# A change to a kernel

A Trainium2 kernel in raw Bass. Each change is traced through the code before it is run; then its result is given, and at the end why.

## The inputs

From the reference program:

~~~python
kernel_name = 'mk_seq_postln_d1_jaxref_r4_4b3da6'
~~~

The reference program's inputs, by name, type and shape:

~~~text
L0_attn_x: float32 [8, 512, 256]
L0_attn_Wq: float32 [256, 256]
L0_attn_bq: float32 [256]
L0_attn_Wk: float32 [256, 256]
L0_attn_bk: float32 [256]
L0_attn_Wv: float32 [256, 256]
L0_attn_bv: float32 [256]
L0_attn_Wg: float32 [256, 256]
L0_attn_bg: float32 [256]
L0_attn_Wo: float32 [256, 256]
L0_attn_bo: float32 [256]
L0_ffn_gate_w: float32 [16, 256]
L0_ffn_w1: float32 [16, 256, 128]
L0_ffn_w2: float32 [16, 128, 256]
L0_ffn_w3: float32 [16, 256, 128]
L0_ffn_ws1: float32 [256, 256]
L0_ffn_ws2: float32 [256, 256]
L0_ffn_ws3: float32 [256, 256]
~~~

## The kernel

This version passes the check below. Parts that the changes do not touch are left out, as marked.

~~~python
from contextlib import ExitStack
import concourse.bass as bass
from concourse import mybir
F32 = mybir.dt.float32
HI = mybir.dt.float16
LO = mybir.dt.bfloat16
U32 = mybir.dt.uint32
I32 = mybir.dt.int32
ALU = mybir.AluOpType
ACT = mybir.ActivationFunctionType
AX_X = mybir.AxisListType.X
P = 128
PLAN_STEPS = 8
LN_EPS = 1e-5
HDIM = 16
GROUPS = 4
TOP_GROUPS = 2
TOP_K = 4
TAKEN = -1.0
FILLER = -2.0
GATING_STEPS = 15
SLOT_STEPS = 3
def attention_and_experts(nc: bass.Bass, x, Wq, bq, Wk, bk, Wv, bv, Wg, bg, Wo, bo,
                          gate_w, w1, w2, w3, ws1, ws2, ws3, plan_consts, out):
    NB, S, D = x.shape
    KC = D // P
    TT = S // P
    E, _, INTER = w1.shape
    SHARED = ws1.shape[1] // INTER
    NCH = SHARED + E
    PAIRS = NCH // 2
    WAVES = 2
    WB = NB // WAVES
    WT = WB * TT
    NPAIR = WT * TOP_K // 2 + E
    PAIR = 2 * P
    MOST = WB * S // PAIR
    REGION = (MOST + 1) * PAIR
    SPARE = NPAIR - WT * TOP_K // 2
    SLOTS = E * REGION + SPARE * PAIR
    RING = 4
    GROUPS_OF_PAIRS = NPAIR // RING
    EARLY = WB - 1
    PLAN_GROUPS = 7
    FILL_ROWS = 512
    FILLS = SPARE * PAIR // FILL_ROWS
    FILLED = 16 * (FILLS + E)
    assert (P, KC, TT, E, INTER, SHARED) == (128, 2, 4, 16, 128, 2) and NPAIR == RING * GROUPS_OF_PAIRS
    assert NB == 8 and WAVES == 2 and PAIRS == 9 and S == 512 and GROUPS_OF_PAIRS == 2 * WB + 4
    assert SPARE * PAIR == FILLS * FILL_ROWS and FILLS == 8
    W13 = 2 * KC * INTER
    WCOLS = W13 + D
    EG = E // GROUPS
    xs_dram = [nc.dram_tensor(f"expert_in{w}", (SLOTS, D), F32, kind="Internal").ap() for w in range(WAVES)]
    ys_dram = [nc.dram_tensor(f"expert_out{w}", (NPAIR * PAIR, D), F32, kind="Internal").ap() for w in range(WAVES)]
    with ExitStack() as ctx:
        def sb(name, shape, dt=F32):
            return ctx.enter_context(nc.sbuf_tensor(name, shape, dt))
        def bank(name):
            return ctx.enter_context(nc.psum_tensor(name, [P, 512], F32))
        def sem(name):
            return ctx.enter_context(nc.semaphore(name))
        x_all = sb("x_all", [P, NB, TT, D])
        x_in = sb("x_in", [P, TT, D])
        x1_sb = sb("x1_sb", [P, TT, D])
        xT_hi = sb("xT_hi", [P, KC, NB, S], HI)
        xT_lo = sb("xT_lo", [P, KC, NB, S], LO)
        wa_hi = sb("wa_hi", [P, KC, 4 * D], HI)
        wa_lo = sb("wa_lo", [P, KC, 4 * D], LO)
        wo_sb = sb("wo_sb", [P, KC, D])
        we_hi = sb("we_hi", [P, NCH, WCOLS], HI)
        we_lo = sb("we_lo", [P, NCH, WCOLS], LO)
        stage = sb("stage", [P, 2, WCOLS])
        wa_stage = sb("wa_stage", [P, KC, 4 * D])
        wa_flat = wa_stage[:, :, :].rearrange("p c n -> p (c n)")
        zeros = wa_flat[:, 0:FILL_ROWS * D // P]
        end_zeros = wa_flat[:, 0:PAIR * D // P].rearrange("p (t d) -> p t d", d=D)
        ident = sb("ident", [P, P])
# ... lines 79 to 111 left out
        g_sel = sb("g_sel", [P, TT, GROUPS])
        masked = sb("masked", [P, TT, E + 8 - TOP_K])
        top8 = sb("top8", [P, TT, 8])
        marked = sb("marked", [P, TT, E + 8 - TOP_K])
        sel_all = sb("sel_all", [P, NB, TT, E], HI)
        c_all = sb("c_all", [P, NB, TT, E])
# ... lines 118 to 120 left out
        starts = plan_sb[:, P + E * E:P + E * E + MOST]
        pair_no = plan_sb[:, P + E * E + MOST:P + E * E + MOST + NPAIR]
        region_start = plan_sb[:, P + E * E + MOST + NPAIR:]
        before = sb("before", [P, P], HI)
        ones = sb("ones", [P, P], HI)
        prefix = sb("prefix", [P, TT, E])
        next_slot = sb("next_slot", [P, E])
        total = sb("total", [P, E])
        work = stage[:, :, :].rearrange("p s n -> p (s n)")
        n_pairs = sb("n_pairs", [P, E])
        pairs_end = sb("pairs_end", [P, E])
        region_left = sb("region_left", [P, E])
        first_pair = sb("first_pair", [P, E])
        closer = sb("closer", [P, WAVES, E])
        slot_of = sb("slot_of", [P, NB, TT, E])
        slot8 = sb("slot8", [P, NB, TT, 8])
        slots = sb("slots", [P, NB, TT, TOP_K], U32)
        result_of = sb("result_of", [P, NB, TT, TOP_K], U32)
        c_of_slot = sb("c_of_slot", [P, NB * TT, TOP_K])
        pair_expert_f = sb("pair_expert_f", [1, NPAIR])
        pair_row_f = sb("pair_row_f", [1, NPAIR])
        pair_chunk = sb("pair_chunk", [1, WAVES * NPAIR, 1], I32)
        pair_row = sb("pair_row", [1, WAVES * NPAIR, 1], I32)
        fill_row = sb("fill_row", [1, WAVES * E, 1], I32)
        a_hi = [sb(f"a_hi{i}", [P, S], HI) for i in range(2)]
        a_lo = [sb(f"a_lo{i}", [P, S], LO) for i in range(2)]
        xsT_hi = [sb(f"xsT_hi{i}", [P, KC, 2 * P], HI) for i in range(2)]
        xsT_lo = [sb(f"xsT_lo{i}", [P, KC, 2 * P], LO) for i in range(2)]
        xs = [kv[:, r, :].rearrange("p (t d) -> p t d", t=2) for r in range(RING)]
        flat = "p c n -> p (c n)"
        ys = [buf[:, :, :].rearrange(flat)[:, i * 2 * D:(i + 1) * 2 * D].rearrange("p (t d) -> p t d", t=2)
              for buf in (k_min, q_exp) for i in range(2)]
        y_got = [buf[:, :, :].rearrange(flat).rearrange("p (k d) -> p k d", k=TOP_K) for buf in (q_fm, gate)]
        y_got += [wa_flat[:, i * TOP_K * D:(i + 1) * TOP_K * D].rearrange("p (k d) -> p k d", k=TOP_K)
                  for i in range(2)]
        o_sb = gated[:, :, :].rearrange(flat).rearrange("p (t d) -> p t d", t=TT)
        a_hi += [wa_hi[:, 0, i * S:(i + 1) * S] for i in range(2)]
        a_lo += [wa_lo[:, 0, i * S:(i + 1) * S] for i in range(2)]
        aT_hi = [wa_hi[:, 1, i * PAIR:(i + 1) * PAIR] for i in range(2)]
        aT_lo = [wa_lo[:, 1, i * PAIR:(i + 1) * PAIR] for i in range(2)]
        s_act = x_in[:, :, :].rearrange(flat)[:, 0:S]
        a_act = x_in[:, :, :].rearrange(flat)[:, S:2 * S]
        s_pair, a_pair = x1_sb[:, 0, :], x1_sb[:, 1, :]
        h_banks = [[bank("h1_even"), bank("h3_even")], [bank("h1_odd"), bank("h3_odd")]]
        kv_bank = h_banks[0]
        qg_bank = h_banks[1]
        y_bank = [bank("y0"), bank("y1")]
        t_bank = [bank("t0"), bank("t1")]
        last_count_bank = h_banks[0][1]
        x_loaded, wa_loaded, small_loaded = sem("x_loaded"), sem("wa_loaded"), sem("small_loaded")
        stage_loaded, out_stored = sem("stage_loaded"), sem("out_stored")
        zeros_ready = sem("zeros_ready")
        zero_filled = [sem(f"zero_filled{w}") for w in range(WAVES)]
        fill_rows_ready, rows_ready = sem("fill_rows_ready"), sem("rows_ready")
        prefixed, slots_step = sem("prefixed"), sem("slots_step")
        dispatched = [sem(f"dispatched{b}") for b in range(NB)]
        xs_loaded = [sem(f"xs_loaded{r}") for r in range(RING)]
        ys_stored = [sem(f"ys_stored{r}") for r in range(RING)]
        y_gathered = [sem(f"y_gathered{i}") for i in range(RING)]
        const_step, const_ready = sem("const_step"), sem("const_ready")
        wa_hi_ready, wa_lo_ready = sem("wa_hi_ready"), sem("wa_lo_ready")
        gw_transposed, gw_hi_ready, gw_lo_ready = sem("gw_transposed"), sem("gw_hi_ready"), sem("gw_lo_ready")
        we_hi_ready, we_lo_ready = sem("we_hi_ready"), sem("we_lo_ready")
        x_transposed, xt_hi_ready, xt_lo_ready = sem("x_transposed"), sem("xt_hi_ready"), sem("xt_lo_ready")
        kv_projected, kv_biased = sem("kv_projected"), sem("kv_biased")
        k_min_ready, k_exp_ready, k_ready = sem("k_min_ready"), sem("k_exp_ready"), sem("k_ready")
        q_projected = sem("q_projected")
        q_exp_ready, q_ready = sem("q_exp_ready"), sem("q_ready")
        g_projected, gate_ready = sem("g_projected"), sem("gate_ready")
        kv_summed, kv_heads_ready = sem("kv_summed"), sem("kv_heads_ready")
        attended, gated_ready = sem("attended"), sem("gated_ready")
        wo_projected, x_biased, residual_ready = sem("wo_projected"), sem("x_biased"), sem("residual_ready")
        bn_ready, mv_ready, var_eps_ready, rstd_ready = sem("bn_ready"), sem("mv_ready"), sem("var_eps_ready"), sem("rstd_ready")
        x1_ready, x1_transposed, x1_kept = sem("x1_ready"), sem("x1_transposed"), sem("x1_kept")
        x1t_hi_ready, x1t_lo_ready = sem("x1t_hi_ready"), sem("x1t_lo_ready")
        logits_ready, gating_step, r_exp_ready = sem("logits_ready"), sem("gating_step"), sem("r_exp_ready")
        c_ready, counted, plan_step = sem("c_ready"), sem("counted"), sem("plan_step")
        count_consts_ready, slots_ready = sem("count_consts_ready"), sem("slots_ready")
        result_step, results_ready = sem("result_step"), sem("results_ready")
        experts_ready, c_of_slot_ready, weight_step = sem("experts_ready"), sem("c_of_slot_ready"), sem("weight_step")
        xs_transposed, xst_hi_ready, xst_lo_ready = sem("xs_transposed"), sem("xst_hi_ready"), sem("xst_lo_ready")
        h_ready, pair_silu_ready, pair_a_ready = sem("h_ready"), sem("pair_silu_ready"), sem("pair_a_ready")
        at_hi_ready, at_lo_ready = sem("at_hi_ready"), sem("at_lo_ready")
        ys_ready, ys_copied, combined = sem("ys_ready"), sem("ys_copied"), sem("combined")
        h1_ready, h3_ready, silu_ready = sem("h1_ready"), sem("h3_ready"), sem("silu_ready")
        a_ready, a_hi_ready, a_lo_ready = sem("a_ready"), sem("a_hi_ready"), sem("a_lo_ready")
        down_done, shared_added = sem("down_done"), sem("shared_added")
        out_ready = sem("out_ready")
        def stage_sources(m):
            if isinstance(m, int) and m == 0:
                return [(ws1[:, s * INTER:(s + 1) * INTER], ws3[:, s * INTER:(s + 1) * INTER],
                         ws2[s * INTER:(s + 1) * INTER, :]) for s in range(SHARED)]
            return [(w1[2 * m - 2 + s], w3[2 * m - 2 + s], w2[2 * m - 2 + s]) for s in range(2)]
        def late(i, n):
            return not isinstance(i, int) or i >= n
        block = ctx.enter_context(nc.Block())
        @block.sync
        def _(sp):
            def load_x(b):
                sp.dma_start(x_in[:, :, :], x[b].rearrange("(t p) d -> p t d", p=P)).then_inc(x_loaded, 16)
            def load_stage(m):
                for s, (a1, a3, a2) in enumerate(stage_sources(m)):
                    for k, src in enumerate((a1, a3)):
                        dst = stage[:, s, 0:W13].rearrange("p (c k i) -> p c k i", c=KC, k=2)[:, :, k, :]
                        sp.dma_start(dst,
                                     src.rearrange("(c p) i -> p c i", p=P)).then_inc(stage_loaded, 16)
                    sp.dma_start(stage[:, s, W13:], a2).then_inc(stage_loaded, 16)
            load_x(0)
            for k, w in enumerate((Wk, Wv, Wq, Wg)):
                sp.dma_start(wa_stage[:, :, k * D:(k + 1) * D],
                             w.rearrange("(c p) n -> p c n", p=P)).then_inc(wa_loaded, 16)
            sp.dma_start(b_kv[:, 0:D], bk.partition_broadcast(P)).then_inc(small_loaded, 16)
            sp.dma_start(b_kv[:, D:], bv.partition_broadcast(P)).then_inc(small_loaded, 16)
            sp.dma_start(b_o[:, :], bo.partition_broadcast(P)).then_inc(small_loaded, 16)
# ... lines 235 to 237 left out
            load_stage(0)
            spare = [x_[E * REGION:, :].rearrange("(n p r) d -> n p (r d)", p=P, r=FILL_ROWS // P) for x_ in xs_dram]
            def rows_of(dram, row):
                return dram[bass.ds(row, PAIR), :].rearrange("(t p) d -> p t d", p=P)
            def fill_spare(i):
                w = i // FILLS
                sp.dma_start(spare[w][i % FILLS], zeros).then_inc(zero_filled[w], 16)
            def fill_ends(w):
                sp.wait_ge(fill_rows_ready, w + 1)
                with sp.Fori(E * w, E * (w + 1)) as i:
                    row = sp.value_load(fill_row[0:1, i, :], min_val=0, max_val=SLOTS - PAIR)
                    sp.dma_start(rows_of(xs_dram[w], row), end_zeros).then_inc(zero_filled[w], 16)
            def next_x(b):
                sp.wait_ge(x_biased, b)
                load_x(b)
            def next_stage(m):
                sp.wait_ge(we_lo_ready, m)
                load_stage(m)
            next_x(1)
            next_stage(1)
            sp.wait_ge(zeros_ready, 1)
            next_x(2)
            next_x(3)
            next_stage(2)
            for b in range(2, 5):
                next_stage(2 * b - 1)
                for i in range(4 * (b - 2), 4 * (b - 1)):
                    fill_spare(i)
                next_x(b + 2)
                next_stage(2 * b)
            next_x(NB - 1)
            for i in range(12, WAVES * FILLS):
                fill_spare(i)
            def load_xs(w, p, r, first=False):
                row = sp.value_load(pair_row[0:1, NPAIR * w + p, :], min_val=0, max_val=SLOTS - PAIR)
                if not first:
                    sp.wait_ge(xs_transposed, NPAIR * w + p - RING + 1)
                sp.dma_start(xs[r][:, :, :], rows_of(xs_dram[w], row)).then_inc(xs_loaded[r], 16)
            def store_ys(w, p, r):
                sp.wait_ge(ys_copied, NPAIR * w + p + 1)
                sp.dma_start(ys_dram[w].rearrange("(g t p) d -> g p t d", t=2, p=P)[p], ys[r][:, :, :]).then_inc(ys_stored[r], 16)
            def store_out(b):
                sp.wait_ge(out_ready, b + 1)
                sp.dma_start(out[b].rearrange("(t p) d -> p t d", p=P), o_sb[:, :, :]).then_inc(out_stored, 16)
            def group(w, q, first=False):
                for r in range(RING):
                    load_xs(w, RING * (q + 1) + r, r)
                    if r > 0:
                        store_ys(w, RING * q + r - 1, r - 1)
                    elif not first:
                        store_ys(w, RING * q - 1, RING - 1)
            last = GROUPS_OF_PAIRS - 1
            fill_ends(0)
            sp.wait_ge(rows_ready, 1)
            for b in range(WB):
                sp.wait_ge(dispatched[b], 16 * TT * TOP_K)
            sp.wait_ge(zero_filled[0], FILLED)
            sp.wait_ge(kv_summed, NB)
            for r in range(RING):
                load_xs(0, r, r, first=True)
            group(0, 0, first=True)
            with sp.Fori(0, 3) as q2:
                group(0, 2 * q2 + 1)
                group(0, 2 * q2 + 2)
            fill_ends(1)
            with sp.Fori(3, (last - 1) // 2) as q2:
                group(0, 2 * q2 + 1)
                group(0, 2 * q2 + 2)
            sp.wait_ge(rows_ready, 2)
            for b in range(WB, NB):
                sp.wait_ge(dispatched[b], 16 * TT * TOP_K)
            sp.wait_ge(zero_filled[1], FILLED)
            for r in range(RING):
                load_xs(1, r, r)
                store_ys(0, RING * last + r - 1, (r - 1) % RING)
            load_xs(1, RING, 0)
            store_ys(0, RING * last + RING - 1, RING - 1)
            for r in range(1, RING):
                load_xs(1, RING + r, r)
                store_ys(1, r - 1, r - 1)
            with sp.Fori(1, 3) as q2:
                group(1, 2 * q2 - 1)
                group(1, 2 * q2)
            with sp.Fori(1, WB) as b:
                store_out(b - 1)
                group(1, 2 * b + 3)
                group(1, 2 * b + 4)
            for r in range(-1, RING):
                store_ys(1, RING * last + r, r % RING)
            with sp.Fori(WB - 1, NB) as b:
                store_out(b)
            sp.wait_ge(out_stored, 16 * NB)
        @block.gpsimd
        def _(pool):
            pool.memset(ident[:, :], 0.0).then_inc(const_step, 1)
            pool.memset(head_mask[:, :, :], 1.0).then_inc(const_step, 1)
            pool.memset(earlier[:, :, :, :], 1.0).then_inc(const_step, 1)
            pool.memset(minus_half[:, :], -0.5).then_inc(const_ready, 1)
            pool.memset(eps[:, :], LN_EPS).then_inc(const_ready, 1)
            pool.memset(masked[:, :, E:], FILLER).then_inc(const_ready, 1)
            pool.wait_ge(const_step, 3)
            pool.affine_select(out=ident[:, :], in_=ident[:, :], compare_op=ALU.not_equal, fill=1.0,
                               base=0, pattern=[[-1, P]], channel_multiplier=1).then_inc(const_ready, 1)
            pool.affine_select(out=earlier[:, :, :, :], in_=earlier[:, :, :, :], compare_op=ALU.is_ge, fill=0.0,
                               base=-1, pattern=[[0, TT], [1, GROUPS], [-1, GROUPS]],
                               channel_multiplier=0).then_inc(const_ready, 1)
            heads = head_mask[:, :, :].rearrange("p c (h e) -> p c h e", e=HDIM)
            pool.affine_select(out=heads, in_=heads, compare_op=ALU.is_ge, fill=0.0, base=0,
                               pattern=[[0, KC], [-HDIM, P // HDIM], [0, HDIM]],
                               channel_multiplier=1).then_inc(const_step, 1)
            pool.wait_ge(const_step, 4)
            pool.affine_select(out=heads, in_=heads, compare_op=ALU.is_ge, fill=0.0, base=HDIM - 1,
                               pattern=[[0, KC], [HDIM, P // HDIM], [0, HDIM]],
                               channel_multiplier=-1).then_inc(const_ready, 1)
            pool.wait_ge(const_ready, 6)
            pool.wait_ge(small_loaded, 16 * 8)
            def rstd_of(ln):
                pool.wait_ge(mv_ready, ln + 1)
                pool.tensor_tensor(var_eps[:, :], mv[:, :, 1], eps[:, :], ALU.add).then_inc(var_eps_ready, 1)
                pool.wait_ge(var_eps_ready, ln + 1)
                pool.tensor_tensor(rstd[:, :], var_eps[:, :], minus_half[:, :], ALU.pow).then_inc(rstd_ready, 1)
            def split_lo(m):
                pool.wait_ge(we_hi_ready, m + 1)
                for s in range(2):
                    c = 2 * m + s
                    last = pool.tensor_tensor(we_lo[:, c, :], stage[:, s, :], we_hi[:, c, :], ALU.subtract)
                last.then_inc(we_lo_ready, 1)
            def x_plus_bias(b):
                pool.wait_ge(x_transposed, KC * (b + 1))
                for t in range(TT):
                    last = pool.tensor_tensor(x_all[:, b, t, :], x_in[:, t, :], b_o[:, :], ALU.add)
                last.then_inc(x_biased, 1)
            def dispatch(b, tiles):
                w = b // WB
                if tiles[0] == 0:
                    pool.wait_ge(slots_ready, b + 1)
                    pool.wait_ge(x1_kept, b + 1)
                for t in tiles:
                    for j in range(TOP_K):
                        pool.indirect_dma_start(xs_dram[w], bass.IndirectOffsetOnAxis(ap=slots[:, b, t, j:j + 1], axis=0),
                                                x_all[:, b, t, :], None).then_inc(dispatched[b], 16)
            def gather(k):
                w, i = k // WT, k % RING
                b, t = k // TT, k % TT
                if k >= RING:
                    pool.wait_ge(combined, TOP_K * (k - RING + 1))
                for j in range(TOP_K):
                    pool.indirect_dma_start(y_got[i][:, j, :], None, ys_dram[w],
                                            bass.IndirectOffsetOnAxis(ap=result_of[:, b, t, j:j + 1], axis=0)
                                            ).then_inc(y_gathered[i], 16)
            x_plus_bias(0)
            split_lo(0)
            x_plus_bias(1)
            rstd_of(0)
            x_plus_bias(2)
            split_lo(1)
            for b in range(2, 5):
                split_lo(2 * b - 2)
                x_plus_bias(b + 1)
                if b >= 3:
                    dispatch(b - 3, range(0, 2))
                rstd_of(b - 1)
                split_lo(2 * b - 1)
                if b >= 3:
                    dispatch(b - 3, range(2, TT))
            split_lo(PAIRS - 1)
            x_plus_bias(6)
            for b in range(5, NB + 1):
                dispatch(b - 3, range(0, 2))
                rstd_of(b - 1)
                dispatch(b - 3, range(2, TT))
            dispatch(NB - 2, range(TT))
            dispatch(NB - 1, range(TT))
            pool.wait_ge(attended, KC * NB)
            pool.wait_ge(gated_ready, KC * NB)
            pool.wait_ge(zero_filled[1], FILLED)
            for w in range(WAVES):
                pool.wait_ge(results_ready, w + 1)
                for r in range(RING):
                    pool.wait_ge(ys_stored[r], 16 * GROUPS_OF_PAIRS * (w + 1))
                for b in range(WB * w, WB * (w + 1)):
                    for t in range(TT):
                        gather(TT * b + t)
                        if b > 0 and t == (1 if w == 0 else TT - 1):
                            rstd_of(NB + b - 1)
            rstd_of(2 * NB - 1)
        @block.scalar
        def _(act):
            act.dma_start(b_q[:, :], bq.rearrange("(c p) -> p c", p=P), allow_slow_non_contiguous=True).then_inc(small_loaded, 16)
            act.dma_start(b_g[:, :], bg.rearrange("(c p) -> p c", p=P), allow_slow_non_contiguous=True).then_inc(small_loaded, 16)
            def xt_hi(b):
                for c in range(KC):
                    act.wait_ge(x_transposed, KC * b + c + 1)
                    act.activation(xT_hi[:, c, b, :], t_bank[c][:, :], ACT.Copy).then_inc(xt_hi_ready, 1)
            def x1t_hi(b):
                for c in range(KC):
                    act.wait_ge(x1_transposed, KC * b + c + 1)
                    act.activation(xT_hi[:, c, b, :], t_bank[c][:, :], ACT.Copy).then_inc(x1t_hi_ready, 1)
            def keep_x1(b):
                act.wait_ge(x1_ready, b + 1)
                act.activation(x_all[:, b, :, :], x1_sb[:, :, :], ACT.Copy).then_inc(x1_kept, 1)
            def split_hi(m):
                act.wait_ge(stage_loaded, 16 * 6 * (m + 1))
                act.activation(we_hi[:, 2 * m, :], stage[:, 0, :], ACT.Copy)
                act.activation(we_hi[:, 2 * m + 1, :], stage[:, 1, :], ACT.Copy).then_inc(we_hi_ready, 1)
            def routing_exp(b):
                act.wait_ge(gating_step, GATING_STEPS * b + 2)
                act.activation(r_exp[:, :, :], r_sub[:, :, :], ACT.Exp).then_inc(r_exp_ready, 1)
            def batch(b, prev, prev2, nxt, early=None, mid=None):
                if prev2:
                    routing_exp(b - 2)
                if early is not None:
                    split_hi(early)
                if nxt:
                    xt_hi(b + 1)
                act.wait_ge(small_loaded, 16 * 8)
                def q_parts(c):
                    act.wait_ge(q_projected, KC * b + c + 1)
                    if prev:
                        act.wait_ge(attended, KC * b)
                    act.activation(q_fm[:, c, :], qg_bank[c][:, :], ACT.Relu, bias=b_q[:, c:c + 1])
                    if prev:
                        act.wait_ge(q_ready, KC * b)
                    act.activation(q_exp[:, c, :], qg_bank[c][:, :], ACT.Exp, bias=b_q[:, c:c + 1]).then_inc(q_exp_ready, 1)
# ... lines 462 to 465 left out
                if prev:
                    x1t_hi(b - 1)
                if mid is not None:
                    split_hi(mid)
                if prev:
# ... lines 471 to 492 left out
            def shared(g):
                act.wait_ge(h1_ready, g + 1)
                if g > 0:
                    act.wait_ge(a_ready, g)
                act.activation(s_act, h_banks[g % 2][0][:, :], ACT.Silu).then_inc(silu_ready, 1)
                act.wait_ge(a_ready, g + 1)
                if g >= 2 * SHARED:
                    act.wait_ge(down_done, g // SHARED - 1)
                act.activation(a_hi[g % 4][:, :], a_act, ACT.Copy).then_inc(a_hi_ready, 1)
# ... lines 502 to 509 left out
            def xst_hi(g, r):
                act.wait_ge(xs_transposed, g + 1)
                if late(g, 2):
                    act.wait_ge(h_ready, g - 1)
                act.activation(xsT_hi[r % 2][:, :, :], t_bank[r % 2][:, :].rearrange("p (c n) -> p c n", c=KC),
                               ACT.Copy).then_inc(xst_hi_ready, 1)
            def ys_copy(g, r, group):
                act.wait_ge(ys_ready, g + 1)
                if late(group, 1):
                    act.wait_ge(ys_stored[r], 16 * group)
                act.activation(ys[r][:, :, :], y_bank[r % 2][:, :].rearrange("p (t d) -> p t d", t=2),
                               ACT.Copy).then_inc(ys_copied, 1)
# ... lines 522 to 532 left out
            def group(q, last=False):
                for r in range(RING):
                    pair(RING * q + r, r, not (last and r == RING - 1))
                    if r > 0:
                        ys_copy(RING * q + r - 1, r - 1, q)
                    elif late(q, 1):
                        ys_copy(RING * q - 1, RING - 1, q - 1)
# ... lines 540 to 554 left out
        def _(dve):
            def xt_lo(b):
                for c in range(KC):
                    dve.wait_ge(xt_hi_ready, KC * b + c + 1)
                    dve.tensor_tensor(xT_lo[:, c, b, :], t_bank[c][:, :], xT_hi[:, c, b, :],
                                      ALU.subtract).then_inc(xt_lo_ready, 1)
            def x1t_lo(b):
                for c in range(KC):
                    dve.wait_ge(x1t_hi_ready, KC * b + c + 1)
                    dve.tensor_tensor(xT_lo[:, c, b, :], t_bank[c][:, :], xT_hi[:, c, b, :],
                                      ALU.subtract).then_inc(x1t_lo_ready, 1)
            def kv_bias(b, t, prev):
                dve.wait_ge(kv_projected, TT * b + t + 1)
                if prev:
                    dve.wait_ge(kv_summed, b)
                dve.tensor_tensor(kv[:, t, :], kv_bank[t % 2][:, :], b_kv[:, :], ALU.add).then_inc(kv_biased, 1)
            def apply_gate(b, has_prev):
                for c in range(KC):
                    dve.wait_ge(attended, KC * b + c + 1)
                    dve.wait_ge(gate_ready, KC * b + c + 1)
                    if has_prev:
                        dve.wait_ge(wo_projected, 2 * b)
                    dve.tensor_tensor(gated[:, c, :], y_bank[c][:, :], gate[:, c, :], ALU.mult).then_inc(gated_ready, 1)
            def norm_stats(rows, ln):
                for t in range(TT):
                    last = dve.bn_stats(bn[:, t, :], rows(t))
                last.then_inc(bn_ready, 1)
                norm_moments(ln)
            def norm_moments(ln):
                dve.wait_ge(bn_ready, ln + 1)
                dve.memset(wait_pad[:, :], 0.0)
                for t in range(TT):
                    last = dve.bn_aggr(mv[:, t, :], bn[:, t, :])
                last.then_inc(mv_ready, 1)
            def x1_rows(t):
                return x1_sb[:, t, :]
            def x_plus_bias(b):
                dve.wait_ge(x_transposed, KC * (b + 1))
                dve.tensor_tensor(x_all[:, b, :, :], x_in[:, :, :],
                                  b_o[:, :].unsqueeze(1).to_broadcast([P, TT, D]), ALU.add).then_inc(x_biased, 1)
            def normalize(rows, outs, ln, done):
                dve.wait_ge(rstd_ready, ln + 1)
                for t in range(TT):
                    last = dve.tensor_scalar(outs(t), rows(t), mv[:, t, 0:1], rstd[:, t:t + 1],
                                             ALU.subtract, ALU.mult)
                last.then_inc(done, 1)
            def residual(b, has_prev):
                dve.wait_ge(x_biased, b + 1)
                if has_prev:
                    dve.wait_ge(x1_transposed, KC * b)
                    dve.wait_ge(x1_kept, b)
                for h in range(2):
                    dve.wait_ge(wo_projected, 2 * b + h + 1)
                    dve.tensor_tensor(x1_sb[:, 2 * h:2 * h + 2, :],
                                      y_bank[h][:, :].rearrange("p (t d) -> p t d", t=2),
                                      x_all[:, b, 2 * h:2 * h + 2, :], ALU.add).then_inc(residual_ready, 1)
                dve.wait_ge(residual_ready, 2 * b + 2)
                norm_stats(x1_rows, b)
            def routing_head(b):
                at = GATING_STEPS * b
                logits = t_bank[1][:, 0:TT * E].rearrange("p (t e) -> p t e", t=TT)
                per_tile = [P, TT, E]
                dve.wait_ge(logits_ready, b + 1)
                dve.tensor_reduce(r_max[:, :], logits, AX_X, ALU.max).then_inc(gating_step, 1)
                dve.wait_ge(gating_step, at + 1)
                dve.tensor_tensor(r_sub[:, :, :], logits, r_max[:, :].unsqueeze(2).to_broadcast(per_tile),
                                  ALU.subtract).then_inc(gating_step, 1)
            def routing_tail(b):
# ... lines 623 to 646 left out
                dve.wait_ge(gating_step, at + 10)
                dve.tensor_scalar(g_sel[:, :, :], g_rank[:, :, :], float(TOP_GROUPS), None, ALU.is_lt).then_inc(gating_step, 1)
                dve.wait_ge(gating_step, at + 11)
                dve.tensor_tensor(masked[:, :, 0:E].rearrange("p t (g e) -> p t g e", g=GROUPS), grouped,
# ... lines 651 to 657 left out
                dve.wait_ge(gating_step, at + 13)
                dve.memset(top8[:, :, TOP_K:], FILLER).then_inc(gating_step, 1)
                dve.wait_ge(gating_step, at + 14)
                dve.memset(wait_pad[:, :], 0.0)
# ... lines 662 to 664 left out
                dve.wait_ge(gating_step, at + 15)
                dve.tensor_scalar(sel_all[:, b, :, :], marked[:, :, 0:E], TAKEN, None, ALU.is_equal)
                dve.scalar_tensor_tensor(c_all[:, b, :, :], marked[:, :, 0:E], TAKEN, score[:, :, :],
                                         ALU.is_equal, ALU.mult).then_inc(c_ready, 1)
            def assign_slots(b, bank):
# ... lines 670 to 682 left out
                dve.wait_ge(slots_step, at + 3)
                dve.tensor_scalar(slots[:, b, :, :], slot8[:, b, :, 0:TOP_K], 1.0, None, ALU.subtract).then_inc(slots_ready, 1)
            def count_region(w, last_batch):
                dve.wait_ge(prefixed, last_batch + 2)
                dve.tensor_tensor(total[:, :], next_slot[:, :], region_start, ALU.subtract).then_inc(plan_step, 1)
                dve.tensor_scalar(fill_row[:, E * w:E * (w + 1), 0], next_slot[0:1, :], 1.0, None,
                                  ALU.subtract).then_inc(fill_rows_ready, 1)
                dve.wait_ge(plan_step, PLAN_STEPS * w + 1)
                dve.wait_ge(fill_rows_ready, w + 1)
                dve.tensor_copy(next_slot[:, :], region_start)
# ... lines 693 to 734 left out
            def place_results(w, part):
# ... lines 736 to 747 left out
                if part == 3:
                    dve.wait_ge(result_step, at + 3)
                    dve.tensor_copy(result_of[:, of_wave, :, :].rearrange("p b t k -> p (b t) k"),
                                    slot8[:, of_wave, :, 0:TOP_K].rearrange("p b t k -> p (b t) k")).then_inc(results_ready, 1)
            def weigh_slots(i, part):
                rows = slice(8 * i, 8 * (i + 1))
                by_slot = [P, 8, TOP_K, E]
                match = work[:, 0:8 * TOP_K * E].rearrange("p (t k e) -> p t k e", t=8, k=TOP_K)
                at = 2 * i
                if part == 0:
# ... lines 758 to 760 left out
                    dve.tensor_tensor(match, slot_of[:, :, :, :].rearrange("p b t e -> p (b t) e")[:, rows, :].unsqueeze(2).to_broadcast(by_slot),
                                      slot8[:, :, :, 0:TOP_K].rearrange("p b t k -> p (b t) k")[:, rows, :].unsqueeze(3).to_broadcast(by_slot),
                                      ALU.is_equal).then_inc(weight_step, 1)
                if part == 1:
# ... lines 765 to 767 left out
                if part == 2:
                    dve.wait_ge(weight_step, at + 2)
                    dve.tensor_reduce(c_of_slot[:, rows, :], match, AX_X, ALU.add).then_inc(c_of_slot_ready, 1)
            def batch(b, prev, prev2, nxt, plan=None):
                if prev:
                    apply_gate(b - 1, prev2)
# ... lines 774 to 781 left out
                dve.wait_ge(kv_biased, TT * (b + 1))
                dve.tensor_scalar(k_min[:, :, :], kv[:, :, 0:D], 0.0, None, ALU.min).then_inc(k_min_ready, 1)
                if prev:
                    normalize(x1_rows, x1_rows, b - 1, x1_ready)
# ... lines 786 to 789 left out
                def q_elu(c):
                    dve.wait_ge(q_exp_ready, KC * b + c + 1)
                    dve.scalar_tensor_tensor(q_fm[:, c, :], q_exp[:, c, :], 1.0, q_fm[:, c, :],
                                             ALU.min, ALU.add).then_inc(q_ready, 1)
# ... lines 794 to 796 left out
                                         ALU.max, ALU.add).then_inc(k_ready, 1)
                q_elu(1)
                if prev:
                    x1t_lo(b - 1)
                dve.wait_ge(kv_summed, b + 1)
                if prev:
                    dve.wait_ge(attended, KC * b)
                dve.tensor_tensor(kv_heads[:, :, :], kv_bank[0][:, 0:KC * P].rearrange("p (c n) -> p c n", c=KC),
                                  head_mask[:, :, :], ALU.mult).then_inc(kv_heads_ready, 1)
                if prev:
                    routing_head(b - 1)
                if prev2:
                    assign_slots(b - 2, t_bank[1])
                if plan:
                    count_region(0, WB - 1)
            xt_lo(0)
            for k in range(2):
                half = slice(2 * D * k, 2 * D * (k + 1))
                dve.wait_ge(wa_hi_ready, k + 1)
                dve.tensor_tensor(wa_lo[:, :, half], wa_stage[:, :, half], wa_hi[:, :, half],
                                  ALU.subtract).then_inc(wa_lo_ready, 1)
            dve.wait_ge(const_ready, 6)
            dve.wait_ge(small_loaded, 16 * 8)
            dve.wait_ge(gw_hi_ready, 1)
            dve.tensor_tensor(gwT_lo[:, :, :], y_bank[0][:, 0:KC * E].rearrange("p (c e) -> p c e", c=KC),
                              gwT_hi[:, :, :], ALU.subtract).then_inc(gw_lo_ready, 1)
            dve.tensor_copy(before[:, :], before_f).then_inc(count_consts_ready, 1)
            dve.memset(ones[:, :], 1.0).then_inc(count_consts_ready, 1)
            dve.wait_ge(wa_lo_ready, 2)
            dve.memset(wa_flat[:, :], 0.0).then_inc(zeros_ready, 1)
            dve.tensor_copy(next_slot[:, :], region_start).then_inc(prefixed, 1)
            batch(0, False, False, True)
            batch(1, True, False, True)
            for b in range(2, 5):
                batch(b, True, True, True)
            batch(5, True, True, True, plan=True)
            batch(6, True, True, True)
            batch(7, True, True, False)
            apply_gate(NB - 1, True)
            for part in range(PLAN_STEPS):
                plan_pairs(0, part)
            def shared_hidden(g, add=None):
                dve.wait_ge(silu_ready, g + 1)
                dve.wait_ge(h3_ready, g + 1)
                if g > 0:
                    dve.wait_ge(a_lo_ready, g)
                dve.tensor_tensor(a_act, h_banks[g % 2][1][:, :], s_act, ALU.mult).then_inc(a_ready, 1)
                if add:
                    combine(1, *add, 0, whole=False)
                dve.wait_ge(a_hi_ready, g + 1)
                dve.tensor_tensor(a_lo[g % 4][:, :], a_act, a_hi[g % 4][:, :], ALU.subtract).then_inc(a_lo_ready, 1)
                if add:
                    for j in range(1, TOP_K):
                        combine(1, *add, j, whole=False)
            def add_shared(n, tiles_seen=0):
                dve.wait_ge(dispatched[n], 16 * TT * TOP_K)
                dve.wait_ge(down_done, n + 1)
                if tiles_seen:
                    dve.wait_ge(combined, TOP_K * tiles_seen)
                for h in range(2):
                    last = dve.tensor_tensor(x_all[:, n, 2 * h:2 * h + 2, :],
                                             y_bank[h][:, :].rearrange("p (t d) -> p t d", t=2),
                                             x_all[:, n, 2 * h:2 * h + 2, :], ALU.add)
                last.then_inc(shared_added, 1)
            shared_hidden(0)
            residual(NB - 1, True)
            shared_hidden(1)
            normalize(x1_rows, x1_rows, NB - 1, x1_ready)
            routing_tail(NB - 2)
            x1t_lo(NB - 1)
            shared_hidden(2)
            routing_head(NB - 1)
            assign_slots(NB - 2, t_bank[1])
            shared_hidden(3)
            add_shared(0)
            shared_hidden(4)
            shared_hidden(5)
            add_shared(1)
            routing_tail(NB - 1)
            add_shared(2)
            def xst_lo(g, r):
                dve.wait_ge(xst_hi_ready, g + 1)
                dve.tensor_tensor(xsT_lo[r % 2][:, :, :], t_bank[r % 2][:, :].rearrange("p (c n) -> p c n", c=KC),
                                  xsT_hi[r % 2][:, :, :], ALU.subtract).then_inc(xst_lo_ready, 1)
            def pair(g, r, ahead=True, add=None, norm=None, whole=True, part=None):
                if ahead:
                    xst_lo(g + 1, r + 1)
                dve.wait_ge(pair_silu_ready, g + 1)
                if late(g, 1):
                    dve.wait_ge(at_lo_ready, g)
                dve.tensor_tensor(a_pair, h_banks[r % 2][0][:, 2 * P:], s_pair, ALU.mult).then_inc(pair_a_ready, 1)
                if add:
                    b, t, j = add
                    combine(0, b, t, j, whole)
                if norm is not None:
                    final_norm(norm, r)
                if part:
                    part[0](*part[1:])
                dve.wait_ge(at_hi_ready, g + 1)
                dve.tensor_tensor(aT_lo[r % 2][:, :], a_pair, aT_hi[r % 2][:, :], ALU.subtract).then_inc(at_lo_ready, 1)
                if add:
                    combine(0, b, t, j + 1, whole)
            def combine(w, b, t, j, whole=True):
                if j == 0:
                    dve.wait_ge(y_gathered[t], 16 * TOP_K * (b + 1))
                if late(b, 1) or t > 0 or j > 0:
                    dve.wait_ge(combined, TOP_K * (TT * b + t) + j)
                weight = c_of_slot[:, TT * b + t, j:j + 1]
                dve.scalar_tensor_tensor(x_all[:, b, t, :], y_got[t][:, j, :], weight, x_all[:, b, t, :],
                                         ALU.mult, ALU.add).then_inc(combined, 1)
                if j == TOP_K - 1 and whole:
                    dve.wait_ge(combined, TOP_K * (TT * b + t + 1))
                    dve.memset(wait_pad[:, :], 0.0)
                    last = dve.bn_stats(bn[:, t, :], x_all[:, b, t, :])
                    if t == TT - 1:
                        last.then_inc(bn_ready, 1)
                        norm_moments(NB + b)
            def final_norm(b, t):
                if t == 0:
                    dve.wait_ge(rstd_ready, NB + b + 1)
                    if late(b, 1):
                        dve.wait_ge(out_stored, 16 * b)
                last = dve.tensor_scalar(o_sb[:, t, :], x_all[:, b, t, :], mv[:, t, 0:1], rstd[:, t:t + 1],
                                         ALU.subtract, ALU.mult)
                if t == TT - 1:
                    last.then_inc(out_ready, 1)
            def group(q, adds=None, norm=None, whole=True, parts=(), last=False):
                for r in range(RING):
                    add = (adds[0], adds[1] + r // 2, 2 * (r % 2)) if adds else None
                    pair(RING * q + r, r, not (last and r == RING - 1), add, norm, whole,
                         parts[r] if r < len(parts) else None)
            q1 = GROUPS_OF_PAIRS
            xst_lo(0, 0)
            assign_slots(NB - 1, last_count_bank)
            count_region(1, NB - 1)
            group(0)
            parts = [(place_results, 0, k) for k in range(4)] + [(plan_pairs, 1, k) for k in range(PLAN_STEPS)]
            parts += [(place_results, 1, k) for k in range(4)]
            parts += [(weigh_slots, i, k) for i in range(NB // 2) for k in range(3)]
            for q in range(1, PLAN_GROUPS + 1):
                group(q, parts=parts[RING * (q - 1):RING * q])
            with dve.Fori(PLAN_GROUPS // 2 + 1, q1 // 2 + 1) as q2:
                group(2 * q2)
                group(2 * q2 + 1)
            dve.wait_ge(c_of_slot_ready, NB // 2)
            dve.wait_ge(shared_added, EARLY)
            group(q1 + 2, (0, 0))
            group(q1 + 3, (0, 2))
            with dve.Fori(1, EARLY) as b:
                group(q1 + 2 + 2 * b, (b, 0), norm=b - 1)
                group(q1 + 3 + 2 * b, (b, 2))
            group(q1 + 2 + 2 * EARLY, (EARLY, 0), norm=EARLY - 1, whole=False)
            group(q1 + 3 + 2 * EARLY, (EARLY, 2), whole=False)
            group(q1 + 2 + 2 * WB)
            group(WAVES * q1 - 1, last=True)
            tiles = [(b, t) for b in range(WB, NB) for t in range(TT)]
            def whole_stats(b):
                norm_stats(lambda t: x_all[:, b, t, :], NB + b)
            def whole_norm(b):
                for t in range(TT):
                    final_norm(b, t)
# ... lines 958 to 972 left out
            for b in range(WB + 2, NB):
                for t in range(TT):
                    for j in range(TOP_K):
                        combine(1, b, t, j)
                    if t == 2:
# ... lines 978 to 981 left out
            def product(dst, sta_hi, sta_lo, mov_hi, mov_lo, start, stop):
                pe.matmul(dst, sta_hi, mov_hi, start=start, stop=False)
                pe.matmul(dst, sta_hi, mov_lo, start=False, stop=False)
                return pe.matmul(dst, sta_lo, mov_hi, start=False, stop=stop)
            def transpose_x(src, done):
                for c in range(KC):
                    for t in range(TT):
                        last = pe.transpose(t_bank[c][:, t * P:(t + 1) * P], src[:, t, c * P:(c + 1) * P],
                                            ident[:, :])
                    last.then_inc(done, 1)
            def project_kv(b, t):
                if not (isinstance(b, int) and b == 0) or t >= 2:
                    pe.wait_ge(kv_biased, TT * b + t - 1)
                if not (isinstance(b, int) and b == 0) and t == 0:
                    pe.wait_ge(kv_heads_ready, b)
                tok = slice(t * P, (t + 1) * P)
                for c in range(KC):
                    last = product(kv_bank[t % 2][:, :], xT_hi[:, c, b, tok], xT_lo[:, c, b, tok],
                                   wa_hi[:, c, 0:2 * D], wa_lo[:, c, 0:2 * D], c == 0, c == KC - 1)
                last.then_inc(kv_projected, 1)
            def project_features(b, m, col, done):
                cols = slice(col + m * P, col + (m + 1) * P)
                for c in range(KC):
                    last = product(qg_bank[m][:, :], wa_hi[:, c, cols], wa_lo[:, c, cols],
                                   xT_hi[:, c, b, :], xT_lo[:, c, b, :], c == 0, c == KC - 1)
                last.then_inc(done, 1)
            def project_out(b):
                for h in range(2):
                    pe.wait_ge(gated_ready, KC * (b + 1))
                    for t in range(2 * h, 2 * h + 2):
                        for c in range(KC):
                            last = pe.matmul(y_bank[h][:, (t % 2) * D:(t % 2 + 1) * D],
                                             gated[:, c, t * P:(t + 1) * P], wo_sb[:, c, :],
                                             start=c == 0, stop=c == KC - 1)
                    last.then_inc(wo_projected, 1)
            def sum_kv(b):
                pe.wait_ge(k_ready, b + 1)
                for c in range(KC):
                    for t in range(TT):
                        last = pe.matmul(kv_bank[0][:, c * P:(c + 1) * P], kv[:, t, c * P:(c + 1) * P],
                                         kv[:, t, D + c * P:D + (c + 1) * P], start=t == 0, stop=t == TT - 1)
                last.then_inc(kv_summed, 1)
            def attend(b):
                pe.wait_ge(kv_heads_ready, b + 1)
                pe.wait_ge(q_ready, KC * (b + 1))
                for c in range(KC):
                    pe.matmul(y_bank[c][:, :], kv_heads[:, c, :], q_fm[:, c, :], start=True,
                              stop=True).then_inc(attended, 1)
            def route(b):
                for t in range(TT):
                    dst = t_bank[1][:, t * E:(t + 1) * E]
                    for c in range(KC):
                        hi, lo = xT_hi[:, c, b, t * P:(t + 1) * P], xT_lo[:, c, b, t * P:(t + 1) * P]
                        pe.matmul(dst, hi, gwT_hi[:, c, :], start=c == 0, stop=False)
                        pe.matmul(dst, hi, gwT_lo[:, c, :], start=False, stop=False)
                        pe.matmul(dst, lo, gwT_hi[:, c, :], start=False, stop=False)
                        last = pe.matmul(dst, lo, gwT_lo[:, c, :], start=False, stop=c == KC - 1)
                last.then_inc(logits_ready, 1)
# ... lines 1040 to 1103 left out
            def up(g, n, par):
                if late(g, 2):
                    pe.wait_ge(a_ready, g - 1)
                for k, done in enumerate((h1_ready, h3_ready)):
                    for c in range(KC):
                        cols = slice((c * 2 + k) * INTER, (c * 2 + k + 1) * INTER)
                        last = product(h_banks[par][k][:, :], we_hi[:, par, cols], we_lo[:, par, cols],
                                       xT_hi[:, c, n, :], xT_lo[:, c, n, :], c == 0, c == KC - 1)
                    last.then_inc(done, 1)
# ... lines 1113 to 1146 left out
            def transpose_xs(g, r, use):
                pe.wait_ge(xs_loaded[r], 16 * use)
                for c in range(KC):
                    for i in range(2):
                        last = pe.transpose(t_bank[r % 2][:, c * 2 * P + i * P:c * 2 * P + (i + 1) * P],
                                            xs[r][:, i, c * P:(c + 1) * P], ident[:, :])
                last.then_inc(xs_transposed, 1)
            def chunk_of(g):
                return pe.value_load(pair_chunk[0:1, g, :], min_val=SHARED, max_val=NCH - 1)
            def up_pair(g, r, chunk):
                pe.wait_ge(xst_lo_ready, g + 1)
                for k in range(2):
                    for c in range(KC):
                        cols = slice((c * 2 + k) * INTER, (c * 2 + k + 1) * INTER)
                        last = product(h_banks[r % 2][0][:, k * PAIR:(k + 1) * PAIR],
                                       we_hi[:, chunk, cols], we_lo[:, chunk, cols],
                                       xsT_hi[r % 2][:, c, :], xsT_lo[r % 2][:, c, :], c == 0, c == KC - 1)
                last.then_inc(h_ready, 1)
# ... lines 1165 to 1219 left out
_INS = ["L0_attn_x", "L0_attn_Wq", "L0_attn_bq", "L0_attn_Wk", "L0_attn_bk", "L0_attn_Wv", "L0_attn_bv",
        "L0_attn_Wg", "L0_attn_bg", "L0_attn_Wo", "L0_attn_bo", "L0_ffn_gate_w", "L0_ffn_w1", "L0_ffn_w2",
        "L0_ffn_w3", "L0_ffn_ws1", "L0_ffn_ws2", "L0_ffn_ws3"]
def _plan_constants(np, token_tiles, experts):
    pairs = token_tiles * TOP_K // 2 + experts
    before = np.triu(np.ones((P, P)), 1)
    up_to_e = np.tril(np.ones((experts, experts))).reshape(1, -1)
    starts = 2 * P * np.arange(token_tiles // 2).reshape(1, -1)
    pair_no = np.arange(pairs).reshape(1, -1)
    region_start = 1 + 2 * P * (token_tiles // 2 + 1) * np.arange(experts).reshape(1, -1)
    rows = [np.broadcast_to(a, (P, a.shape[1])) for a in (before, up_to_e, starts, pair_no, region_start)]
    return np.concatenate(rows, axis=1).astype(np.float32)
def kernel(**inputs):
# ... lines 1233 to 1240 left out
    for name in _INS + ["plan_consts"]:
        a = _np.ascontiguousarray(sources[name])
        arrays[f"in_{name}"] = a
        args.append(nc.dram_tensor(f"in_{name}", a.shape, mybir.dt.from_np(a.dtype), kind="ExternalInput").ap())
    shape = arrays["in_L0_attn_x"].shape
    args.append(nc.dram_tensor("out_0", shape, F32, kind="ExternalOutput").ap())
# ... lines 1247 to 1250 left out
~~~

## The check

Each version is built for the chip and then run in the instruction-level simulator with its race detector on. The run must end, and the outputs must be finite and agree with the reference within bounds. A version can fail by a data race, a semaphore race, a deadlock, NaN or inf, wrong values, a read of memory that it has not written, or a refusal by the build. The simulator fills memory that was never written with NaN and refuses most reads of bytes that still belong to an earlier tile.

## Change 1, to the kernel above

~~~diff
--- before.py
+++ after.py
@@ -173,10 +173,10 @@
         zero_filled = [sem(f"zero_filled{w}") for w in range(WAVES)]
         fill_rows_ready, rows_ready = sem("fill_rows_ready"), sem("rows_ready")
         prefixed, slots_step = sem("prefixed"), sem("slots_step")
-        dispatched = [sem(f"dispatched{b}") for b in range(NB)]
+        dispatched = [[sem(f"dispatched{b}_even"), sem(f"dispatched{b}_odd")] for b in range(NB)]
         xs_loaded = [sem(f"xs_loaded{r}") for r in range(RING)]
         ys_stored = [sem(f"ys_stored{r}") for r in range(RING)]
-        y_gathered = [sem(f"y_gathered{i}") for i in range(RING)]
+        y_gathered = [[sem(f"y_gathered{i}_even"), sem(f"y_gathered{i}_odd")] for i in range(RING)]
         const_step, const_ready = sem("const_step"), sem("const_ready")
         wa_hi_ready, wa_lo_ready = sem("wa_hi_ready"), sem("wa_lo_ready")
         gw_transposed, gw_hi_ready, gw_lo_ready = sem("gw_transposed"), sem("gw_hi_ready"), sem("gw_lo_ready")
@@ -290,7 +290,8 @@
             fill_ends(0)
             sp.wait_ge(rows_ready, 1)
             for b in range(WB):
-                sp.wait_ge(dispatched[b], 16 * TT * TOP_K)
+                for half in dispatched[b]:
+                    sp.wait_ge(half, 8 * TT * TOP_K)
             sp.wait_ge(zero_filled[0], FILLED)
             sp.wait_ge(kv_summed, NB)
             for r in range(RING):
@@ -305,7 +306,8 @@
                 group(0, 2 * q2 + 2)
             sp.wait_ge(rows_ready, 2)
             for b in range(WB, NB):
-                sp.wait_ge(dispatched[b], 16 * TT * TOP_K)
+                for half in dispatched[b]:
+                    sp.wait_ge(half, 8 * TT * TOP_K)
             sp.wait_ge(zero_filled[1], FILLED)
             for r in range(RING):
                 load_xs(1, r, r)
@@ -374,17 +376,23 @@
                     pool.wait_ge(x1_kept, b + 1)
                 for t in tiles:
                     for j in range(TOP_K):
+                        sent = (TOP_K * t + j) // 2
+                        if sent > 0:
+                            pool.wait_ge(dispatched[b][j % 2], 16 * sent)
                         pool.indirect_dma_start(xs_dram[w], bass.IndirectOffsetOnAxis(ap=slots[:, b, t, j:j + 1], axis=0),
-                                                x_all[:, b, t, :], None).then_inc(dispatched[b], 16)
+                                                x_all[:, b, t, :], None).then_inc(dispatched[b][j % 2], 16)
             def gather(k):
                 w, i = k // WT, k % RING
                 b, t = k // TT, k % TT
                 if k >= RING:
                     pool.wait_ge(combined, TOP_K * (k - RING + 1))
                 for j in range(TOP_K):
+                    got = TOP_K // 2 * (k // RING) + j // 2
+                    if got > 0:
+                        pool.wait_ge(y_gathered[i][j % 2], 16 * got)
                     pool.indirect_dma_start(y_got[i][:, j, :], None, ys_dram[w],
                                             bass.IndirectOffsetOnAxis(ap=result_of[:, b, t, j:j + 1], axis=0)
-                                            ).then_inc(y_gathered[i], 16)
+                                            ).then_inc(y_gathered[i][j % 2], 16)
             x_plus_bias(0)
             split_lo(0)
             x_plus_bias(1)
@@ -849,7 +857,8 @@
                     for j in range(1, TOP_K):
                         combine(1, *add, j, whole=False)
             def add_shared(n, tiles_seen=0):
-                dve.wait_ge(dispatched[n], 16 * TT * TOP_K)
+                for half in dispatched[n]:
+                    dve.wait_ge(half, 8 * TT * TOP_K)
                 dve.wait_ge(down_done, n + 1)
                 if tiles_seen:
                     dve.wait_ge(combined, TOP_K * tiles_seen)
@@ -898,7 +907,8 @@
                     combine(0, b, t, j + 1, whole)
             def combine(w, b, t, j, whole=True):
                 if j == 0:
-                    dve.wait_ge(y_gathered[t], 16 * TOP_K * (b + 1))
+                    for half in y_gathered[t]:
+                        dve.wait_ge(half, 8 * TOP_K * (b + 1))
                 if late(b, 1) or t > 0 or j > 0:
                     dve.wait_ge(combined, TOP_K * (TT * b + t) + j)
                 weight = c_of_slot[:, TT * b + t, j:j + 1]
~~~

### Trace

1. The diff by hunk.
 - Declarations: `dispatched` turns from 8 semaphores into 8 pairs, and `y_gathered` from 4 into 4 pairs.
 - Sync, wave 0 and wave 1: one wait for `16 * TT * TOP_K` becomes two waits for `8 * TT * TOP_K`, one per half.
 - Gpsimd `dispatch`: a wait on the half's earlier count precedes each scatter but the first on each half, and the scatter increments `dispatched[b][j % 2]`.
 - Gpsimd `gather`: the same with `y_gathered[i][j % 2]` and `got`.
 - Vector `add_shared`: two waits on the halves of `dispatched[n]`.
 - Vector `combine`: two waits on the halves of `y_gathered[t]`, `8 * TOP_K * (b + 1)` each.
 No buffer, bank, shape or access pattern changes.

2. Declarations. Is there room for 12 more semaphores? The printed `sem(` calls come to about 103, and 115 after the change. The Trainium skill's overview gives 256 hardware semaphores per NeuronCore, of which some are reserved. Even with some kept by the runtime there is likely room. The new names `dispatched0_even`, `y_gathered0_odd` and so on do not collide with a printed name.

3. Do old-style uses remain, where a list would be passed to `wait_ge`? The printed uses of `dispatched` are the two sync loops, `dispatch` and `add_shared`; those of `y_gathered` are `gather` and `combine`. All are edited. Some bodies are partly left out, so unseen uses cannot be excluded. No printed line shows one.

4. `dispatch`, the counts. `sent = (TOP_K * t + j) // 2` with TOP_K = 4.
 - t=0: j=0 gives 0, no wait; j=1 gives 0, no wait; j=2 gives 1, even >= 16; j=3 gives 1, odd >= 16.
 - t=1: j=0 gives 2, even >= 32; j=1 gives 2, odd >= 32; j=2 and j=3 give 3, so 48.
 - t=2, j=0: 8//2 = 4, even >= 64. Earlier even scatters are two from t=0 and two from t=1, thus 4 * 16 = 64.
 - t=3, j=3: 15//2 = 7, odd >= 112; earlier odd scatters are 2+2+2+1 = 7.
 Each wait asks for exactly what has already been issued on that half, so it can always be met.

5. Does the split into `range(0, 2)` and `range(2, TT)` break the count? The second call starts with t=2 and waits for 64, which the first call's four scatters per half deliver. Both calls are on the gpsimd stream in that order, with `rstd_of` or `split_lo` between. The counts come from t and not from the call, so they agree.

6. Can a wait be met by the wrong increments? Partial counts were the danger: the Trainium skill's DMA page says that two DMAs in flight on one semaphore can fill the count before the first has landed, so one semaphore per in-flight slot is needed. Here a scatter on the even half is issued only after all earlier ones on that half reached their full multiple of 16. Hence at most one DMA per half is in flight, and 16 * sent means that all those have landed. Each half belongs to one b, so no other batch adds to it.

7. Totals for the readers. Each half gets TT * 2 = 8 scatters, 128 in all. `8 * TT * TOP_K` is 8 * 4 * 4 = 128. Sync waits for both halves of b = 0..3 before the first `load_xs(0, ...)`, and of b = 4..7 before the first `load_xs(1, ...)`. All 16 scatters of a batch are covered, as under 256 before.

8. `add_shared` overwrites `x_all[:, n]`, the scatters' source. It waits for 128 on even and on odd, so every scatter of batch n has finished reading. The read-before-write order is kept. The name `half` inside `add_shared` is local, so the slice called `half` in the vector body is not disturbed.

9. Could the new gpsimd waits make a cycle? A scatter's inputs are `slots` and `x_all`, guarded by `slots_ready` and `x1_kept` at tiles[0] == 0, met before the first scatter. Once issued, it needs no other engine's later work. So the added waits only delay gpsimd until its own DMAs land. The later `split_lo`, `x_plus_bias` and `rstd_of` start later but nothing an issued scatter needs depends on them. No cycle arises.

 A vector 2-port instruction may hold off descriptor generation, but only for the length of that instruction.

10. `gather`. RING = TT = 4, so i = t and k // RING = b. `got = 2 * b + j // 2`.
 - k=0: j=0 and j=1 no wait; j=2 even >= 16; j=3 odd >= 16.
 - k=4 (b=1, t=0): j=0 even >= 32, two gathers having been issued on that half at k=0; j=2 even >= 48.
 - k=31 (b=7, t=3): j=3 asks 16 * 15 = 240, after 14 gathers from b=0..6 plus j=1 of this one, 15 in all.
 All are satisfied by issues earlier on the queue, with one DMA in flight per half.

11. `combine` with b as a loop register. `y_gathered[t]` is indexed by `adds[1] + r // 2` or by a Python t, so the list lookup is static. The bound `8 * TOP_K * (b + 1)` is 32(b+1): b=0 gives 32 = two gathers per half; b=1 gives 64; b=7 gives 256. Each half receives 32 per round, so both waits mean all four columns of `y_got[t]` have landed. The expression has the same form as the former 64(b+1), so no new kind of operand is asked of the build.

12. Can the next round's gathers fill those counts early or overwrite `y_got`? Gather k waits `combined >= TOP_K * (k - RING + 1)`. At k=4 that is 4, when all four combines of tile 0 are complete. These come after the wait for 32 on each half. Thus increments past 32 begin only after the vector waits were passed, and the buffer is free.

13. Does serialising j inside `gather` meet a vector cycle? `combine` at j=0 waits for all four gathers; none of the four waits for that combine, only for the tile four back. The interleaved `rstd_of(NB + b - 1)` keeps its place. No cycle is added.

14. Neighbours. Before `combine` there are now up to three separate waits, and before `add_shared` up to four. The kernel already puts longer runs of `wait_ge` ahead of an instruction, such as `results_ready` with four `ys_stored` waits before a gather. `wait_ge` on gpsimd for a DMA semaphore already appears with `zero_filled[1]`. All increments remain 16.

15. Weighing. Every count matches its issues, every reader covers both halves, and no partial count is ambiguous. The riskiest access is `combine` reading `y_got[t]`: it is closed by the two waits for `8 * TOP_K * (b + 1)` together with gather's wait on `combined`. What remains is an unseen use of the old list form in left-out lines. The forecast is a pass.

Verdict before the run: it passes the check (chance of passing: 94 in 100).

### Result

The version passed the check. It also gave the right result on a Trainium2 chip.

## Why change 1 passed

A near version failed with a semaphore race:

~~~text
SemaphoreRace: Pool (I-1631) waits for semaphore $112 dispatched0 >= 16, which can be met by Pool (I-1625) (incremented it to 16) and also by Pool (I-1628) (incremented it to 32): on hardware the wait may pass after either.
~~~

From that version to this one (the hunks that bear on the fault; 5 others are left out):

~~~diff
--- before.py
+++ after.py
@@ -175,8 +174,8 @@
         fill_rows_ready, rows_ready = sem("fill_rows_ready"), sem("rows_ready")
         prefixed, slots_step = sem("prefixed"), sem("slots_step")
-        dispatched = [sem(f"dispatched{b}") for b in range(NB)]
+        dispatched = [[sem(f"dispatched{b}_even"), sem(f"dispatched{b}_odd")] for b in range(NB)]
         xs_loaded = [sem(f"xs_loaded{r}") for r in range(RING)]
         ys_stored = [sem(f"ys_stored{r}") for r in range(RING)]
-        y_gathered = [sem(f"y_gathered{i}") for i in range(RING)]
+        y_gathered = [[sem(f"y_gathered{i}_even"), sem(f"y_gathered{i}_odd")] for i in range(RING)]
         const_step, const_ready = sem("const_step"), sem("const_ready")
         wa_hi_ready, wa_lo_ready = sem("wa_hi_ready"), sem("wa_lo_ready")
@@ -376,8 +377,9 @@
                 for t in tiles:
                     for j in range(TOP_K):
-                        if TOP_K * t + j >= IN_FLIGHT:
-                            pool.wait_ge(dispatched[b], 16 * (TOP_K * t + j - IN_FLIGHT + 1))
+                        sent = (TOP_K * t + j) // 2
+                        if sent > 0:
+                            pool.wait_ge(dispatched[b][j % 2], 16 * sent)
                         pool.indirect_dma_start(xs_dram[w], bass.IndirectOffsetOnAxis(ap=slots[:, b, t, j:j + 1], axis=0),
-                                                x_all[:, b, t, :], None).then_inc(dispatched[b], 16)
+                                                x_all[:, b, t, :], None).then_inc(dispatched[b][j % 2], 16)
             def gather(k):
                 w, i = k // WT, k % RING
@@ -386,9 +388,10 @@
                     pool.wait_ge(combined, TOP_K * (k - RING + 1))
                 for j in range(TOP_K):
-                    if j >= IN_FLIGHT:
-                        pool.wait_ge(y_gathered[i], 16 * (TOP_K * (k // RING) + j - IN_FLIGHT + 1))
+                    got = TOP_K // 2 * (k // RING) + j // 2
+                    if got > 0:
+                        pool.wait_ge(y_gathered[i][j % 2], 16 * got)
                     pool.indirect_dma_start(y_got[i][:, j, :], None, ys_dram[w],
                                             bass.IndirectOffsetOnAxis(ap=result_of[:, b, t, j:j + 1], axis=0)
-                                            ).then_inc(y_gathered[i], 16)
+                                            ).then_inc(y_gathered[i][j % 2], 16)
             x_plus_bias(0)
             split_lo(0)
~~~

The weakest place is `dispatch` for batch 0 at t=0, j=2, the first scatter that must wait for an earlier one while another is still in flight.

The near version kept one `dispatched[b]` and waited for `16 * (TOP_K * t + j - IN_FLIGHT + 1)`, which is 16 there if `IN_FLIGHT` is 2; its value is not printed, but the 16 in the message fits. Scatters j=0 and j=1 could then both be outstanding on that semaphore. The message says that the wait "dispatched0 >= 16" can be met by I-1625 or by I-1628. The message has them bring the count to 16 and to 32, and in the printed code only batch 0's scatters increment `dispatched0`, so they are its first two, j=0 and j=1 at t=0.

The deciding rule is in the message and in the Trainium skill's DMA page: two DMAs in flight on one semaphore can fill a count before the first has landed, so where a wait counts only the first of them, each in-flight slot needs its own.

Here `pool.wait_ge(dispatched[b][j % 2], 16 * sent)` stands before each increment of that half, apart from the first. At j=2 the even half has had one scatter and the wait asks for 16; the j=1 scatter counts on the odd half. So a half has at most one DMA in flight, and every such wait asks for all that was issued on it. Two scatters can still overlap.

`gather` has the same form through `16 * got`. The near message names only `dispatched0`; its old gather wait had the same shape, but no run shows a report on it.

The trace in hindsight. The forecast was right, and for the real cause. Step 6 decided it: at most one DMA per half is in flight, so a count cannot be reached by a mixture. Steps 2, 4 and 10 supply the counts, which recount correctly: 112 for the last odd scatter, 240 for the odd half at k=31, and 103 semaphores growing to 115.



Step 3 rested partly on left-out lines, for an unseen use of the old list form. The pass settles that doubt, and with it the semaphore room in step 2 and the absence of a cycle in steps 9 and 13. The chip run was also right.

To carry over. When a DMA issue loop is throttled to several in flight, check that each partial wait on a semaphore counts everything issued on it so far, except increments ordered after those it counts. One semaphore per in-flight slot, each waited on before its next increment, gives that.
